# A change to a kernel

A Trainium2 kernel in raw Bass. Each change is traced through the code before it is run; then its result is given, and at the end why.

## The inputs

From the reference program:

~~~python
kernel_name = 'mk_audio_tower_d1_tok_audfeat1024_r4_1b0c00'
~~~

The reference program's inputs, by name, type and shape:

~~~text
x: float32 [16, 375, 256]
L0_tok_W: float32 [256, 768]
L0_tok_b: float32 [256]
L0_attn_Wi: float32 [768, 256]
L0_attn_conv_w: float32 [384, 1, 4]
L0_attn_conv_b: float32 [384]
L0_attn_Wg: float32 [768, 384]
L0_attn_bg: float32 [768]
L0_attn_forget_base: float32 [384]
L0_attn_Wo: float32 [256, 384]
L0_ffn_w1: float32 [1024, 256]
L0_ffn_b1: float32 [1024]
L0_ffn_w2: float32 [256, 1024]
L0_ffn_b2: float32 [256]
~~~

## The kernel

This version passes the check below. Parts that the changes do not touch are left out, as marked.

~~~python
from contextlib import ExitStack
import concourse.bass as bass
from concourse import mybir
ALU = mybir.AluOpType
ACT = mybir.ActivationFunctionType
F32 = mybir.dt.float32
F32R = mybir.dt.float32r
P = 128
NSEQ = 16
T_IN = 375
DIM = 256
SHIFTS = (0, 3, 6)
T = T_IN - SHIFTS[-1]
TP = T + 1
TT = 123
NT = T // TT
KX = DIM // P
HID = 384
KH = HID // P
FF = 1024
KF = FF // P
PART = ((0, 5), (5, 8))
LAST_PART = ((0, 3), (3, 6), (6, 8))
TAPS = 4
# ... lines 25 to 28 left out
S_CONVW, S_CONVB, S_BG, S_BASE, S_B1 = 0, 12, 15, 21, 24
S_COLS = 32
SP_STEPS = 20
BANK_FG = (7, 0, 1, 5, 6, 4)
BANK_T2 = (2, 3)
BANK_TOK = (7, 0, 1)
# ... lines 35 to 42 stand in the diff
BANK_FFN = 2
def need(eng, sem, value):
    if isinstance(value, int) and value <= 0:
        return
# ... lines 47 to 52 stand in the diff
    with ExitStack() as ctx:
        def sb(name, shape, dt=F32):
            return ctx.enter_context(nc.sbuf_tensor(name, shape, dt))
        def sem(name):
            return ctx.enter_context(nc.semaphore(name))
        ps = ctx.enter_context(nc.psum_tensor("ps", [P, 8, 512], F32))
        tok_wh, tok_wl = sb("tok_wh", [P, NJ, DIM], F32R), sb("tok_wl", [P, NJ, DIM], F32R)
        wi_h, wi_l = sb("wi_h", [P, KX, 2 * HID], F32R), sb("wi_l", [P, KX, 2 * HID], F32R)
        wg_h, wg_l = sb("wg_h", [P, KH, 2 * HID], F32R), sb("wg_l", [P, KH, 2 * HID], F32R)
        wo_h, wo_l = sb("wo_h", [P, KH, DIM], F32R), sb("wo_l", [P, KH, DIM], F32R)
        w1_sign = sb("w1_sign", [P, KX, FF], F32R)
        w2_sign = sb("w2_sign", [P, KF, DIM], F32R)
        stage_a, stage_b = sb("stage_a", [P, 2048]), sb("stage_b", [P, 2048])
        par = sb("par", [P, S_COLS])
        row = sb("row", [P, 2, DIM])
        alpha1 = sb("alpha1", [P, KF])
        alpha2 = sb("alpha2", [P, DIM])
# ... lines 70 to 73 left out
        ones = sb("ones", [P, P])
# ... lines 75 to 80 left out
        outb = sb("outb", [P, 2, NT, DIM])
        ffn_s = sb("ffn_s", [P, NT, DIM])
        xn1, xn2 = sb("xn1", [P, NT, DIM]), sb("xn2", [P, NT, DIM])
# ... lines 84 to 89 left out
        xb_h, xb_l = sb("xb_h", [P, KX, TP], F32R), sb("xb_l", [P, KX, TP], F32R)
        uc = sb("uc", [P, KH, T])
# ... lines 92 to 94 left out
        gate = sb("gate", [P, 2, KH, T])
        decay = sb("decay", [P, KH, T])
        beta = sb("beta", [P, KH, T])
        state = sb("state", [P, KH, T])
        y_h, y_l = sb("y_h", [P, KH, T], F32R), sb("y_l", [P, KH, T], F32R)
        g = sb("g", [P, KF, T])
        stage_c = g[:, :, :].rearrange("p a b -> p (a b)")[:, 0:KH * 2 * HID]
        g_h, g_l = sb("g_h", [P, KF, T], F32R), sb("g_l", [P, KF, T], F32R)
        in_x = [sem("in_x0"), sem("in_x1")]
        in_tok = [sem("in_tok0"), sem("in_tok1")]
        in_wi, in_wg, in_wo = sem("in_wi"), sem("in_wg"), sem("in_wo")
        in_w1, in_w2, in_par, in_row = sem("in_w1"), sem("in_w2"), sem("in_par"), sem("in_row")
        out_stored = [sem("out_stored0"), sem("out_stored1")]
        consts_ready, ident_zero, ident_ready, pads_ready = (
            sem("consts_ready"), sem("ident_zero"), sem("ident_ready"), sem("pads_ready"))
        w_hi, w_lo = sem("w_hi"), sem("w_lo")
        sp_step, sp_exp = sem("sp_step"), sem("sp_exp")
        sign_part, signs_ready = sem("sign_part"), sem("signs_ready")
        folded = sem("folded")
        abs_ready, alpha_sum, alpha_ready = sem("abs_ready"), sem("alpha_sum"), sem("alpha_ready")
        x_hi, x_split = sem("x_hi"), sem("x_split")
        tok_done, h_ready = sem("tok_done"), sem("h_ready")
# ... lines 117 to 119 left out
        xn1_ready, t1_done, xa_hi, xa_lo = sem("xn1_ready"), sem("t1_done"), sem("xa_hi"), sem("xa_lo")
        gi_done = sem("gi_done")
        tap0_ready, taps, u_hi, u_lo = sem("tap0_ready"), sem("taps"), sem("u_hi"), sem("u_lo")
        gate_ready = sem("gate_ready")
        fg_done, tanh_ready = sem("fg_done"), sem("tanh_ready")
        decay_ready, sq_ready, ln_ready, beta_ready = (
            sem("decay_ready"), sem("sq_ready"), sem("ln_ready"), sem("beta_ready"))
        v_ready, xt_ready, scanned, y_ready, y_hi, y_lo = (
            sem("v_ready"), sem("xt_ready"), sem("scanned"), sem("y_ready"), sem("y_hi"), sem("y_lo"))
        att_done, h2_ready = sem("att_done"), sem("h2_ready")
        xn2_ready, t2_done, xb_hi, xb_lo = sem("xn2_ready"), sem("t2_done"), sem("xb_hi"), sem("xb_lo")
        ff1_done, g_ready, g_hi, g_lo = sem("ff1_done"), sem("g_ready"), sem("g_hi"), sem("g_lo")
        ffn_done, ffn_scaled, outb_ready, out_ready = (
            sem("ffn_done"), sem("ffn_scaled"), sem("outb_ready"), sem("out_ready"))
        def raw(a):
            return a.bitcast(F32)
# ... lines 136 to 143 left out
        def exists(i):
            return not isinstance(i, int) or 0 <= i < NSEQ
        block = ctx.enter_context(nc.Block())
        @block.sync
        def _(sp_eng):
            def load(n, p):
                need(sp_eng, x_split, n - 1)
                sp_eng.dma_start(x_raw[:, p], xT[n]).then_inc(in_x[p], 16)
# ... lines 152 to 157 stand in the diff
                sp_eng.dma_start(stage_a[:, cols], wtokT[:, cols]).then_inc(in_tok[k], 16)
            sp_eng.dma_start(stage_b[:, 0:KX * 2 * HID], wiT).then_inc(in_wi, 16)
            load(1, 1)
            sp_eng.dma_start(stage_c[:, :], wgT).then_inc(in_wg, 16)
# ... lines 162 to 176 stand in the diff
            pool.memset(ones[:, :], 1.0).then_inc(consts_ready, 1)
            pool.memset(mhalf[:, :], -0.5).then_inc(consts_ready, 1)
            pool.memset(ln_bias[:, :], 0.25 * (1.0 + BETA_EPS)).then_inc(consts_ready, 1)
            for padded in (xa_h, xa_l, xb_h, xb_l):
                pool.memset(raw(padded[:, :, T:TP]), 0.0).then_inc(pads_ready, 1)
# ... lines 182 to 185 left out
            def split_x(n, p):
                pool.wait_ge(x_hi, n + 1)
                hi, lo = (x1_h, x1_l) if at(n, 1) else (x_h[:, :, :], x_l[:, :, :])
                pool.tensor_tensor(lo, x_raw[:, p], raw(hi), ALU.subtract).then_inc(x_split, 1)
            def rsqrt(n, which):
# ... lines 191 to 214 stand in the diff
            rsqrt(1, 0)
# ... lines 216 to 231 stand in the diff
        def _(act):
            act.dma_start(par[:, :], params).then_inc(in_par, 16)
            act.dma_start(row[:, :, :], rows.partition_broadcast(P)).then_inc(in_row, 16)
            act.wait_ge(sp_step, 2)
            act.activation(sp[:, 2], sp[:, 1], ACT.Exp, scale=-1.0).then_inc(sp_exp, 1)
# ... lines 237 to 242 stand in the diff
                    need(act, tok_done, 3 * n)
                dst = x1_h if at(n, 1) else x_h[:, :, :]
                act.activation(dst, x_raw[:, p], ACT.Copy).then_inc(x_hi, 1)
            x_part(0, 0)
            for k in (0, 1):
                js = slice(k * NJ // 2, (k + 1) * NJ // 2)
                hi_part(tok_wh[:, js], tok_raw[:, js], in_tok[k])
            x_part(1, 1)
            hi_part(wi_h[:, :, :].rearrange("p a b -> p (a b)"), stage_b[:, 0:KX * 2 * HID], in_wi)
            hi_part(wg_h[:, :, :].rearrange("p a b -> p (a b)"), stage_c[:, :], in_wg)
            def xa_parts(n, banks):
                for c in range(KX):
                    act.wait_ge(t1_done, 2 * n + c + 1)
# ... lines 256 to 263 stand in the diff
                        need(act, u_lo, 3 * n)
                    act.activation(uc[:, c], ps[:, BANK_U[c], 0:T], ACT.Identity,
                                   scale=par[:, S_CONVW + TAPS * c + 3:S_CONVW + TAPS * c + 4],
                                   bias=par[:, S_CONVB + c:S_CONVB + c + 1]).then_inc(tap0_ready, 1)
            def gate_gelu(n, p):
                for c in range(KH):
                    act.wait_ge(gi_done, 6 * n + KH + c + 1)
                    if c == 0:
                        need(act, y_ready, n - 1)
                    act.activation(gate[:, p, c], ps[:, BANK_GATE[c], 0:T], ACT.Gelu).then_inc(gate_ready, 1)
            def u_parts(n):
                need(act, fg_done, 6 * n)
# ... lines 276 to 283 stand in the diff
                    if m == KH:
                        need(act, y_lo, n)
                    dst = decay[:, m] if m < KH else state[:, m - KH]
                    act.activation(dst, ps[:, BANK_FG[m], 0:T], ACT.Tanh, scale=0.5,
                                   bias=half_bg[:, m:m + 1]).then_inc(tanh_ready, 1)
            def xb_parts(n, banks=BANK_T2):
                for c in range(KX):
                    act.wait_ge(t2_done, 2 * n + c + 1)
                    if c == 0:
                        need(act, ff1_done, 8 * n)
                    act.activation(xb_h[:, c, 0:T], ps[:, banks[c], 0:T], ACT.Copy).then_inc(xb_hi, 1)
# ... lines 295 to 306 stand in the diff
                act.wait_ge(ln_ready, n + 1)
                act.activation(beta[:, :, :], beta[:, :, :], ACT.Exp, scale=0.5).then_inc(beta_ready, 1)
            def ffn_gelu(n, half, chunks=None):
                for c in chunks or range(*parts(n)[half]):
# ... lines 311 to 317 stand in the diff
                act.wait_ge(g_ready, 8 * n + b)
# ... lines 319 to 375 stand in the diff
            for part in range(len(parts(n))):
                ffn_gelu(n, part)
                ffn_hi(n, part)
        @block.vector
        def _(dve):
            step = [0]
            def sp_op(ins):
                step[0] += 1
                ins.then_inc(sp_step, 1)
                dve.wait_ge(sp_step, step[0])
# ... lines 386 to 390 left out
            def softplus():
# ... lines 392 to 396 left out
                last = 9
                for k in range(last, 0, -1):
                    src = sp[:, 4] if k < last else sp[:, 5]
                    if k == last:
                        ins = dve.memset(sp[:, 5], 0.0)
# ... lines 402 to 412 left out
            def lo_part(k, dst, src, hi):
                dve.wait_ge(w_hi, k)
                dve.tensor_tensor(dst, src, raw(hi), ALU.subtract).then_inc(w_lo, 1)
            def flat(a):
                return a[:, :, :].rearrange("p a b -> p (a b)")
# ... lines 418 to 421 left out
            def signs(k, dst, stage, arrived):
                dve.wait_ge(arrived, 16)
                dve.tensor_scalar(dst, stage, 0.0, None, ALU.is_lt).then_inc(sign_part, 1)
                dve.wait_ge(sign_part, k)
                dve.scalar_tensor_tensor(out=dst, in0=stage, scalar=0.0, in1=raw(dst), op0=ALU.is_gt,
                                         op1=ALU.subtract).then_inc(signs_ready, 1)
            def add_tok(n, p):
                for t in range(NT):
                    dve.wait_ge(tok_done, 3 * n + t + 1)
                    if t == 0:
                        need(dve, outb_ready, n - 1)
                    dve.tensor_tensor(h[0:TT, p, t], ps[0:TT, BANK_TOK[t], 0:DIM], row[0:TT, 0],
# ... lines 434 to 440 stand in the diff
                dve.tensor_tensor(mo[0:TT, :, 0:2], st[:, :, 1:3], st[:, :, 4:6], ALU.add).then_inc(sums_ready[which], 1)
                dve.tensor_tensor(mo[0:TT, :, 2], st[:, :, 1], st[:, :, 4], ALU.subtract).then_inc(sums_ready[which], 1)
                dve.wait_ge(sums_ready[which], 2 * n + 2)
                dve.tensor_scalar(mo[0:TT, :, 3], mo[0:TT, :, 1], 1.0 / DIM, LN_EPS, ALU.mult,
                                  ALU.add).then_inc(terms_ready[which], 1)
                dve.scalar_tensor_tensor(out=mo[0:TT, :, 4], in0=mo[0:TT, :, 2], scalar=0.25, in1=mo[0:TT, :, 2],
                                         op0=ALU.mult, op1=ALU.mult).then_inc(terms_ready[which], 1)
                dve.tensor_scalar(mean[which][0:TT, :], mo[0:TT, :, 0], 0.5, None, ALU.mult).then_inc(
# ... lines 449 to 452 left out
            def norm(n, p, which, xn, ready, transposed):
                dve.wait_ge(rstd_ready[which], n + 1)
                need(dve, transposed, 2 * n)
                for t in range(NT):
                    dve.tensor_scalar(xn[0:TT, t], h[0:TT, p, t], mean[which][0:TT, t:t + 1],
                                      rstd[which][0:TT, t:t + 1], ALU.subtract, ALU.mult).then_inc(ready, 1)
            def xa_low(n, banks):
                for c in range(KX):
                    dve.wait_ge(xa_hi, 2 * n + c + 1)
                    dve.tensor_tensor(xa_l[:, c, 0:T], ps[:, banks[c], 0:T], raw(xa_h[:, c, 0:T]),
                                      ALU.subtract).then_inc(xa_lo, 1)
            def conv(n, delays):
# ... lines 465 to 474 left out
            def u_low(n):
                for c in range(KH):
                    dve.wait_ge(u_hi, 3 * n + c + 1)
                    dve.tensor_tensor(u_l[:, c, 0:T], uc[:, c], raw(u_h[:, c, 0:T]), ALU.subtract).then_inc(u_lo, 1)
            def input_term(n):
                dve.wait_ge(tanh_ready, 6 * n + 6)
                dve.scalar_tensor_tensor(out=state[:, :, :], in0=state[:, :, :], scalar=1.0, in1=uc[:, :, :],
                                         op0=ALU.add, op1=ALU.mult).then_inc(v_ready, 1)
            def xb_low(n, banks=BANK_T2):
                for c in range(KX):
                    dve.wait_ge(xb_hi, 2 * n + c + 1)
                    dve.tensor_tensor(xb_l[:, c, 0:T], ps[:, banks[c], 0:T], raw(xb_h[:, c, 0:T]),
                                      ALU.subtract).then_inc(xb_lo, 1)
            def scale_input(n):
                dve.wait_ge(v_ready, n + 1)
                dve.wait_ge(beta_ready, n + 1)
                dve.tensor_tensor(state[:, :, :], state[:, :, :], beta[:, :, :], ALU.mult).then_inc(xt_ready, 1)
            def recur(n):
                dve.wait_ge(xt_ready, n + 1)
                for c in range(KH):
                    dve.tensor_tensor_scan(state[:, c], decay[:, c], state[:, c], 0.0, ALU.mult,
                                           ALU.add).then_inc(scanned, 1)
            def gated(n, p):
                dve.wait_ge(scanned, 3 * n + 3)
                dve.wait_ge(gate_ready, 3 * n + 3)
                dve.tensor_tensor(state[:, :, :], state[:, :, :], gate[:, p], ALU.mult).then_inc(y_ready, 1)
            def y_low(n):
                dve.wait_ge(y_hi, n + 1)
                dve.tensor_tensor(y_l[:, :, :], state[:, :, :], raw(y_h[:, :, :]), ALU.subtract).then_inc(y_lo, 1)
            def ffn_low(n, half):
                a, b = parts(n)[half]
                dve.wait_ge(g_hi, 2 * n + half + 1)
                dve.tensor_tensor(g_l[:, a:b], g[:, a:b], raw(g_h[:, a:b]), ALU.subtract).then_inc(g_lo, 1)
            def add_att(n, p):
                banks = BANK_ATT_LAST if at(n, NSEQ - 1) else BANK_ATT
                for t in range(NT):
                    dve.wait_ge(att_done, 3 * n + t + 1)
                    dve.tensor_tensor(h[0:TT, p, t], h[0:TT, p, t], ps[0:TT, banks[t], 0:DIM],
                                      ALU.add).then_inc(h2_ready, 1)
                for t in range(NT):
                    dve.wait_ge(h2_ready, 3 * n + t + 1)
                    dve.bn_stats(stats[1][0:TT, t], h[0:TT, p, t]).then_inc(bn_ready[1], 1)
                moments(n, 1)
            def scale_ffn(n):
                dve.wait_ge(ffn_done, n + 1)
                need(dve, out_ready, n)
                prod = ps[0:TT, BANK_FFN:BANK_FFN + 2].rearrange("p b n -> p (b n)")
                for t in range(NT):
# ... lines 523 to 589 stand in the diff
                for k, (a, b) in enumerate(pairs):
                    ins = pe.matmul(acc, a, b, start=(first and k == 0), stop=(last and k == len(pairs) - 1))
                return ins
            def A(n):
                pe.wait_ge(x_split, n + 1)
                xs = (x1_h, x1_l) if at(n, 1) else (x_h, x_l)
                for t in range(NT):
                    if at(n, 1):
                        pe.wait_ge(h_ready, t + 1)
                    else:
                        need(pe, tanh_ready, 6 * (n - 1) + t + 1)
                    for j in range(NJ):
# ... lines 602 to 605 left out
                        ins = split_product(ps[0:TT, BANK_TOK[t], 0:DIM],
# ... lines 607 to 609 left out
            def transposes(n, xn, ready, banks, done):
                for t in range(NT):
                    pe.wait_ge(ready, 3 * n + t + 1)
                    for c in range(KX):
                        ins = pe.transpose(ps[:, banks[c], t * TT:(t + 1) * TT], xn[0:TT, t, c * P:(c + 1) * P],
                                           ident[0:TT, 0:TT])
                        if t == NT - 1:
                            ins.then_inc(done, 1)
            def B(n, prev):
                for m in range(2 * KH):
# ... lines 620 to 627 stand in the diff
                    f0 = HID + m * P if m < KH else (m - KH) * P
                    for k in range(KX):
                        wh, wl = wi_h[:, k, f0:f0 + P], wi_l[:, k, f0:f0 + P]
                        if m == 0:
                            pe.wait_ge(xa_lo, 2 * n + k + 1)
# ... lines 633 to 641 stand in the diff
                    for k in range(KH):
                        wh, wl = wg_h[:, k, m * P:(m + 1) * P], wg_l[:, k, m * P:(m + 1) * P]
                        if m == 0:
                            pe.wait_ge(u_lo, 3 * n + k + 1)
                        ins = split_product(ps[:, BANK_FG[m], 0:TP], [(wh, u_h[:, k]), (wl, u_h[:, k]), (wh, u_l[:, k])],
# ... lines 647 to 743 stand in the diff
def kernel(x, L0_tok_W, L0_tok_b, L0_attn_Wi, L0_attn_conv_w, L0_attn_conv_b, L0_attn_Wg, L0_attn_bg,
           L0_attn_forget_base, L0_attn_Wo, L0_ffn_w1, L0_ffn_b1, L0_ffn_w2, L0_ffn_b2):
    import numpy as np
    import concourse.bacc as bacc
    from concourse.bass_utils import run_bass_kernel_spmd
    def cols(v):
        return np.asarray(v).reshape(-1, P).T
# ... lines 751 to 769 left out
~~~

## The check

Each version is built for the chip and then run in the instruction-level simulator with its race detector on. The run must end, and the outputs must be finite and agree with the reference within bounds. A version can fail by a data race, a semaphore race, a deadlock, NaN or inf, wrong values, a read of memory that it has not written, or a refusal by the build. The simulator fills memory that was never written with NaN and refuses most reads of bytes that still belong to an earlier tile.

## Change 1, to the kernel above

~~~diff
--- before.py
+++ after.py
@@ -35,8 +35,10 @@
 BANK_E = (5, 6, 4, 2, 3, 1, 5, 6)
 BANK_T1 = (7, 0)
 BANK_T1_FIRST = (5, 6)
-BANK_ATT_LAST = (7, 0, 4)
+BANK_E_NEXT_LAST = (7, 0, 1, 2, 3, 5, 6, 4)
+BANK_ATT_LAST = (7, 0, 1)
 BANK_T2_LAST = (7, 0)
+BANK_FFN_LAST = (7, 0, 4)
 BANK_U = (7, 0, 1)
 BANK_GATE = (2, 3, 4)
 BANK_ATT = (5, 6, 4)
@@ -47,6 +49,8 @@
     eng.wait_ge(sem, value)
 def parts(n):
     return LAST_PART if at(n, NSEQ - 1) else PART
+def e_banks(n):
+    return BANK_E_NEXT_LAST if at(n, NSEQ - 2) else BANK_E
 def at(i, k):
     return isinstance(i, int) and i == k
 def tower(nc, xT, wtokT, wiT, wgT, woT, w1T, w2T, params, rows, out):
@@ -152,6 +156,10 @@
             def store(n, p):
                 need(sp_eng, out_ready, n + 1)
                 sp_eng.dma_start(out[n], outb[0:TT, p]).then_inc(out_stored[p], 16)
+            def store_tiles(n, p):
+                for t in range(NT):
+                    sp_eng.wait_ge(out_ready, n + 1 + t)
+                    sp_eng.dma_start(out[n][:, t], outb[0:TT, p, t]).then_inc(out_stored[p], 16)
             load(0, 0)
             for k in (0, 1):
                 cols = slice(k * NJ // 2 * DIM, (k + 1) * NJ // 2 * DIM)
@@ -162,15 +170,19 @@
             sp_eng.wait_ge(w_hi, 2)
             sp_eng.wait_ge(w_lo, 2)
             sp_eng.dma_start(stage_a[:, :], w1T).then_inc(in_w1, 16)
+            sp_eng.wait_ge(w_hi, 4)
+            sp_eng.wait_ge(w_lo, 3 + KH)
+            sp_eng.dma_start(stage_c[:, 0:KH * DIM], woT).then_inc(in_wo, 16)
+            sp_eng.dma_start(stage_b[:, :], w2T).then_inc(in_w2, 16)
             def body(i, p):
                 if exists(i + 2):
                     load(i + 2, p)
                 if exists(i - 1):
                     store(i - 1, 1 - p)
             steps(sp_eng, body)
-            store(NSEQ - 1, (NSEQ - 1) % 2)
-            for p in (0, 1):
-                sp_eng.wait_ge(out_stored[p], 16 * (NSEQ // 2))
+            store_tiles(NSEQ - 1, (NSEQ - 1) % 2)
+            sp_eng.wait_ge(out_stored[0], 16 * (NSEQ // 2))
+            sp_eng.wait_ge(out_stored[1], 16 * (NSEQ // 2 - 1 + NT))
         @block.gpsimd
         def _(pool):
             pool.memset(ident[:, :], 0.0).then_inc(ident_zero, 1)
@@ -191,24 +203,43 @@
                 pool.wait_ge(veps_ready[which], n + 1)
                 pool.tensor_tensor(rstd[which][0:TT, :], var_eps[which][0:TT, :], mhalf[0:TT, :],
                                    ALU.pow).then_inc(rstd_ready[which], 1)
+            def residual(n, p):
+                rsqrt(n, 1)
+                if not at(n, 0) and not at(n, 1):
+                    pool.wait_ge(out_stored[p], 8 * (n - p))
+                for t in range(NT):
+                    ins = pool.tensor_tensor(outb[0:TT, p, t], h[0:TT, p, t], row[0:TT, 1], ALU.add)
+                ins.then_inc(outb_ready, 1)
+            folds = []
+            def fold(k, stage, columns):
+                pool.wait_ge(abs_ready, k + 1)
+                half = KX * FF // 2
+                while half >= columns:
+                    pool.tensor_tensor(stage[:, 0:half], stage[:, 0:half], stage[:, half:2 * half],
+                                       ALU.add).then_inc(folded, 1)
+                    folds.append(half)
+                    if half > columns:
+                        pool.wait_ge(folded, len(folds))
+                    half //= 2
             def body(i, p):
+                if at(i, 1):
+                    residual(0, 0)
                 if exists(i + 1) and not at(i, 0):
                     rsqrt(i + 1, 0)
+                if at(i, 1):
+                    fold(1, stage_b, DIM)
                 if exists(i + 2):
                     split_x(i + 2, p)
-                rsqrt(i, 1)
-                if not at(i, 0) and not at(i, 1):
-                    pool.wait_ge(out_stored[p], 8 * (i - p))
-                for t in range(NT):
-                    ins = pool.tensor_tensor(outb[0:TT, p, t], h[0:TT, p, t], row[0:TT, 1], ALU.add)
-                ins.then_inc(outb_ready, 1)
+                if at(i, 0):
+                    fold(0, stage_a, FF)
+                else:
+                    residual(i, p)
                 if exists(i - 1):
                     finish(i - 1, 1 - p)
             def finish(n, p):
                 pool.wait_ge(outb_ready, n + 1)
                 pool.wait_ge(ffn_scaled, n + 1)
                 pool.tensor_tensor(outb[0:TT, p], outb[0:TT, p], ffn_s[0:TT], ALU.add).then_inc(out_ready, 1)
-            folds = 0
             split_x(0, 0)
             split_x(1, 1)
             rsqrt(0, 0)
@@ -216,16 +247,6 @@
             pool.wait_ge(tok_done, 6)
             for padded in (u_h, u_l):
                 pool.memset(raw(padded[:, :, T:TP]), 0.0).then_inc(pads_ready, 1)
-            for k, stage in enumerate((stage_a, stage_b)):
-                pool.wait_ge(abs_ready, k + 1)
-                half = KX * FF // 2
-                while half >= (FF, DIM)[k]:
-                    ins = pool.tensor_tensor(stage[:, 0:half], stage[:, 0:half], stage[:, half:2 * half], ALU.add)
-                    ins.then_inc(folded, 1)
-                    if half > (FF, DIM)[k]:
-                        folds += 1
-                        pool.wait_ge(folded, 1 + folds)
-                    half //= 2
             pool.wait_ge(in_row, 16)
             steps(pool, body)
         @block.scalar
@@ -237,6 +258,9 @@
             def hi_part(dst, src, arrived):
                 act.wait_ge(arrived, 16)
                 act.activation(dst, src, ACT.Copy).then_inc(w_hi, 1)
+            def magnitudes(k, stage):
+                act.wait_ge(signs_ready, k + 1)
+                act.activation(stage[:, :], stage[:, :], ACT.Abs).then_inc(abs_ready, 1)
             def x_part(n, p):
                 act.wait_ge(in_x[p], 8 * (n - p) + 16)
                 if not at(n, 1):
@@ -256,8 +280,8 @@
                     if c == 0:
                         need(act, gi_done, 6 * n)
                     act.activation(xa_h[:, c, 0:T], ps[:, banks[c], 0:T], ACT.Copy).then_inc(xa_hi, 1)
-            def last_tap(n):
-                for c in range(KH):
+            def last_tap(n, chunks=range(KH)):
+                for c in chunks:
                     act.wait_ge(gi_done, 6 * n + c + 1)
                     if c == 0:
                         need(act, v_ready, n)
@@ -276,8 +300,8 @@
                 for c in range(KH):
                     act.wait_ge(taps, 9 * n + 6 + c + 1)
                     act.activation(u_h[:, c, 0:T], uc[:, c], ACT.Copy).then_inc(u_hi, 1)
-            def gates_tanh(n):
-                for m in range(2 * KH):
+            def gates_tanh(n, ms=range(2 * KH)):
+                for m in ms:
                     act.wait_ge(fg_done, 6 * n + m + 1)
                     if m == 0:
                         need(act, scanned, 3 * n)
@@ -295,12 +319,17 @@
             def decays(n):
                 act.preload_act_table_set("natural_log_exp_and_others")
                 for c in range(KH):
+                    if at(n, 0):
+                        last_tap(1, [c])
                     act.wait_ge(tanh_ready, 6 * n + c + 1)
                     act.activation(decay[:, c], decay[:, c], ACT.Exp, scale=decay_c[:, c:c + 1],
                                    bias=decay_c[:, c:c + 1]).then_inc(decay_ready, 1)
-                act.wait_ge(decay_ready, 3 * n + 3)
-                need(act, xt_ready, n)
-                act.activation(beta[:, :, :], decay[:, :, :], ACT.Square).then_inc(sq_ready, 1)
+                if at(n, NSEQ - 1):
+                    xb_parts(n - 1)
+                else:
+                    act.wait_ge(decay_ready, 3 * n + 3)
+                    need(act, xt_ready, n)
+                    act.activation(beta[:, :, :], decay[:, :, :], ACT.Square).then_inc(sq_ready, 1)
                 act.wait_ge(sq_ready, n + 1)
                 act.activation(beta[:, :, :], beta[:, :, :], ACT.Ln, scale=-0.25,
                                bias=ln_bias[:, 0:1]).then_inc(ln_ready, 1)
@@ -311,7 +340,7 @@
                     act.wait_ge(ff1_done, 8 * n + c + 1)
                     if c == parts(n)[half][0]:
                         need(act, g_lo, 2 * n if at(n, NSEQ - 1) else 2 * n - 1 + half)
-                    act.activation(g[:, c], ps[:, BANK_E[c], 0:T], ACT.Gelu, scale=alpha1[:, c:c + 1],
+                    act.activation(g[:, c], ps[:, e_banks(n)[c], 0:T], ACT.Gelu, scale=alpha1[:, c:c + 1],
                                    bias=par[:, S_B1 + c:S_B1 + c + 1]).then_inc(g_ready, 1)
             def ffn_hi(n, half):
                 a, b = parts(n)[half]
@@ -319,57 +348,72 @@
                 need(act, ffn_done, n)
                 act.activation(g_h[:, a:b], g[:, a:b],
                                ACT.Copy).then_inc(g_hi, 1)
+            def y_part_chunk(n, c):
+                act.wait_ge(y_ready, n + 1 + c)
+                if c == 0:
+                    act.wait_ge(att_done, 3 * n)
+                act.activation(y_h[:, c], state[:, c], ACT.Copy).then_inc(y_hi, 1)
             def y_part(n):
                 act.wait_ge(y_ready, n + 1)
                 need(act, att_done, 3 * n)
                 act.activation(y_h[:, :, :], state[:, :, :], ACT.Copy).then_inc(y_hi, 1)
             act.wait_ge(in_par, 16)
-            xa_parts(0, BANK_T1)
-            act.wait_ge(w_hi, 4)
-            act.wait_ge(w_lo, 4)
-            act.dma_start(stage_c[:, 0:KH * DIM], woT).then_inc(in_wo, 16)
-            act.dma_start(stage_b[:, :], w2T).then_inc(in_w2, 16)
+            xa_parts(0, BANK_T1_FIRST)
             last_tap(0)
             gate_gelu(0, 0)
             xa_parts(1, BANK_T1_FIRST)
             u_parts(0)
-            act.wait_ge(sp_step, SP_STEPS)
-            for k, stage in enumerate((stage_a, stage_b)):
-                act.wait_ge(signs_ready, k + 1)
-                act.activation(stage[:, :], stage[:, :], ACT.Abs).then_inc(abs_ready, 1)
+            hi_part(wo_h[:, :, :].rearrange("p a b -> p (a b)"), stage_c[:, 0:KH * DIM], in_wo)
+            def first(i, p):
+                gates_tanh(0)
+                act.wait_ge(sp_step, SP_STEPS)
+                decays(0)
+                u_parts(1)
+                gate_gelu(1, 1)
+                y_part(0)
+                x_part(2, 0)
+                magnitudes(0, stage_a)
+            def last(i, p):
+                n = NSEQ - 1
+                gates_tanh(n, range(KH))
+                decays(n)
+                gates_tanh(n, range(KH, 2 * KH))
+                ffn_gelu(n - 1, 0, range(0, 3))
+                y_part_chunk(n, 0)
+                ffn_gelu(n - 1, 0, range(3, 4))
+                y_part_chunk(n, 1)
+                ffn_gelu(n - 1, 0, range(4, 5))
+                y_part_chunk(n, 2)
+                ffn_hi(n - 1, 0)
+                ffn_gelu(n - 1, 1)
+                ffn_hi(n - 1, 1)
             def body(i, p):
+                if at(i, 0):
+                    return first(i, p)
+                if at(i, NSEQ - 1):
+                    return last(i, p)
                 gates_tanh(i)
-                if exists(i - 1):
+                if at(i, 1):
+                    magnitudes(1, stage_b)
+                    decays(i)
                     xb_parts(i - 1)
-                decays(i)
-                if at(i, 1):
-                    act.wait_ge(w_lo, 5)
-                    act.wait_ge(alpha_ready, 2)
-                if at(i, 0):
-                    hi_part(wo_h[:, :, :].rearrange("p a b -> p (a b)"), stage_c[:, 0:KH * DIM], in_wo)
-                if exists(i - 1):
-                    ffn_gelu(i - 1, 0, range(0, 4))
-                if exists(i + 1) and not at(i, 0):
-                    xa_parts(i + 1, BANK_T1)
-                if exists(i - 1):
-                    ffn_gelu(i - 1, 0, range(4, 5))
-                if at(i, NSEQ - 1):
-                    y_part(i)
-                if exists(i - 1):
-                    ffn_hi(i - 1, 0)
-                    ffn_gelu(i - 1, 1)
-                if not at(i, NSEQ - 1):
-                    y_part(i)
-                if exists(i + 1):
-                    last_tap(i + 1)
-                if exists(i - 1):
-                    ffn_hi(i - 1, 1)
-                if exists(i + 1):
-                    gate_gelu(i + 1, 1 - p)
+                    act.wait_ge(w_lo, 4 + KH)
+                    act.wait_ge(alpha_ready, 1)
+                else:
+                    xb_parts(i - 1)
+                    decays(i)
+                ffn_gelu(i - 1, 0, range(0, 4))
+                xa_parts(i + 1, BANK_T1)
+                ffn_gelu(i - 1, 0, range(4, 5))
+                ffn_hi(i - 1, 0)
+                ffn_gelu(i - 1, 1)
+                y_part(i)
+                last_tap(i + 1)
+                ffn_hi(i - 1, 1)
+                gate_gelu(i + 1, 1 - p)
                 if exists(i + 2):
                     x_part(i + 2, p)
-                if exists(i + 1):
-                    u_parts(i + 1)
+                u_parts(i + 1)
             steps(act, body)
             n = NSEQ - 1
             xb_parts(n, BANK_T2_LAST)
@@ -434,7 +478,6 @@
                                       ALU.add).then_inc(h_ready, 1)
                     dve.wait_ge(h_ready, 3 * n + t + 1)
                     dve.bn_stats(stats[0][0:TT, t], h[0:TT, p, t]).then_inc(bn_ready[0], 1)
-                moments(n, 0)
             def moments(n, which):
                 st, mo = stats[which][0:TT], moment[which]
                 dve.wait_ge(bn_ready[which], 3 * n + 3)
@@ -523,67 +566,131 @@
                     ins = dve.tensor_tensor(ffn_s[0:TT, t], prod[:, t * DIM:(t + 1) * DIM], alpha2[0:TT, :],
                                             ALU.mult)
                 ins.then_inc(ffn_scaled, 1)
+            def wg_low(k):
+                cols = slice(k * 2 * HID, (k + 1) * 2 * HID)
+                lo_part(4, wg_l[:, k], stage_c[:, cols], wg_h[:, k])
             dve.wait_ge(in_row, 16)
             add_tok(0, 0)
+            moments(0, 0)
             norm(0, 0, 0, xn1, xn1_ready, t1_done)
-            lo_part(4, flat(wg_l), stage_c[:, :], flat(wg_h))
             add_tok(1, 1)
-            xa_low(0, BANK_T1)
+            wg_low(0)
+            xa_low(0, BANK_T1_FIRST)
+            moments(1, 0)
+            wg_low(1)
             norm(1, 1, 0, xn1, xn1_ready, t1_done)
+            wg_low(2)
             conv(0, (1, 2, 3))
             u_low(0)
             xa_low(1, BANK_T1_FIRST)
             softplus()
-            signs(1, flat(w1_sign), stage_a[:, :], in_w1)
-            signs(2, flat(w2_sign), stage_b[:, :], in_w2)
+            lo_part(5, flat(wo_l), stage_c[:, 0:KH * DIM], flat(wo_h))
+            def first(i, p):
+                signs(1, flat(w1_sign), stage_a[:, :], in_w1)
+                input_term(0)
+                conv(1, (1, 2, 3))
+                scale_input(0)
+                u_low(1)
+                recur(0)
+                gated(0, 0)
+                y_low(0)
+                signs(2, flat(w2_sign), stage_b[:, :], in_w2)
+            def last(i, p):
+                n = NSEQ - 1
+                for c in range(KH):
+                    dve.wait_ge(decay_ready, 3 * n + c + 1)
+                    ins = dve.tensor_tensor(beta[:, c], decay[:, c], decay[:, c], ALU.mult)
+                ins.then_inc(sq_ready, 1)
+                xb_low(n - 1)
+                def input_chunk(c):
+                    dve.wait_ge(tanh_ready, 6 * n + KH + c + 1)
+                    dve.scalar_tensor_tensor(out=state[:, c], in0=state[:, c], scalar=1.0, in1=uc[:, c],
+                                             op0=ALU.add, op1=ALU.mult).then_inc(v_ready, 1)
+                def scale_chunk(c):
+                    if c == 0:
+                        dve.wait_ge(beta_ready, n + 1)
+                    dve.wait_ge(v_ready, n + 1 + c)
+                    dve.tensor_tensor(state[:, c], state[:, c], beta[:, c], ALU.mult).then_inc(xt_ready, 1)
+                def scan_chunk(c):
+                    dve.wait_ge(xt_ready, n + 1 + c)
+                    dve.tensor_tensor_scan(state[:, c], decay[:, c], state[:, c], 0.0, ALU.mult,
+                                           ALU.add).then_inc(scanned, 1)
+                def gated_chunk(c):
+                    dve.wait_ge(scanned, 3 * n + 1 + c)
+                    if c == 0:
+                        dve.wait_ge(gate_ready, 3 * n + 3)
+                    dve.tensor_tensor(state[:, c], state[:, c], gate[:, p, c], ALU.mult).then_inc(y_ready, 1)
+                def low_chunk(c):
+                    dve.wait_ge(y_hi, n + 1 + c)
+                    dve.tensor_tensor(y_l[:, c], state[:, c], raw(y_h[:, c]), ALU.subtract).then_inc(y_lo, 1)
+                input_chunk(0)
+                input_chunk(1)
+                scale_chunk(0)
+                scale_chunk(1)
+                scan_chunk(0)
+                input_chunk(2)
+                gated_chunk(0)
+                scan_chunk(1)
+                scale_chunk(2)
+                gated_chunk(1)
+                scan_chunk(2)
+                low_chunk(0)
+                gated_chunk(2)
+                low_chunk(1)
+                low_chunk(2)
+                ffn_low(n - 1, 0)
+                ffn_low(n - 1, 1)
+                add_att(n, p)
+                norm(n, p, 1, xn2, xn2_ready, t2_done)
+                scale_ffn(n - 1)
             def body(i, p):
+                if at(i, 0):
+                    return first(i, p)
+                if at(i, NSEQ - 1):
+                    return last(i, p)
                 input_term(i)
-                if exists(i - 1):
-                    xb_low(i - 1)
-                if exists(i + 1) and not at(i, 0):
-                    add_tok(i + 1, 1 - p)
+                if at(i, 1):
+                    add_att(0, 0)
+                    norm(0, 0, 1, xn2, xn2_ready, t2_done)
+                    dve.wait_ge(alpha_sum, 1)
+                    dve.tensor_scalar(alpha1[:, :], ps[:, BANK_ATT[2], 0:2 * KF:2], 1.0 / DIM, None,
+                                      ALU.mult).then_inc(alpha_ready, 1)
+                xb_low(i - 1)
+                add_tok(i + 1, 1 - p)
+                moments(i + 1, 0)
                 scale_input(i)
-                if exists(i + 1) and not at(i, 0):
-                    norm(i + 1, 1 - p, 0, xn1, xn1_ready, t1_done)
+                norm(i + 1, 1 - p, 0, xn1, xn1_ready, t1_done)
                 recur(i)
-                if exists(i + 1) and not at(i, 0):
-                    xa_low(i + 1, BANK_T1)
+                xa_low(i + 1, BANK_T1)
                 gated(i, p)
-                if at(i, NSEQ - 1):
-                    y_low(i)
-                if exists(i - 1):
-                    ffn_low(i - 1, 0)
-                if at(i, 0):
-                    lo_part(5, flat(wo_l), stage_c[:, 0:KH * DIM], flat(wo_h))
-                if at(i, 0):
-                    dve.wait_ge(alpha_sum, 1)
-                    dve.tensor_scalar(alpha1[:, :], ps[:, 5, 0:2 * KF:2], 1.0 / DIM, None,
-                                      ALU.mult).then_inc(alpha_ready, 1)
-                    dve.wait_ge(alpha_sum, 2)
-                    dve.tensor_scalar(alpha2[:, :], ps[:, 6, 0:DIM], 1.0 / FF, None, ALU.mult).then_inc(alpha_ready, 1)
-                if not at(i, NSEQ - 1):
-                    y_low(i)
-                if exists(i + 1):
-                    conv(i + 1, (1,))
-                if exists(i - 1):
-                    ffn_low(i - 1, 1)
-                if exists(i + 1):
-                    conv(i + 1, (2, 3))
-                    u_low(i + 1)
+                ffn_low(i - 1, 0)
+                y_low(i)
+                conv(i + 1, (1,))
+                ffn_low(i - 1, 1)
+                conv(i + 1, (2, 3))
+                u_low(i + 1)
                 add_att(i, p)
                 norm(i, p, 1, xn2, xn2_ready, t2_done)
-                if exists(i - 1):
-                    scale_ffn(i - 1)
+                if at(i, 1):
+                    dve.wait_ge(alpha_sum, 2)
+                    dve.tensor_scalar(alpha2[:, :], ps[:, BANK_FFN + 1, DIM:2 * DIM], 1.0 / FF, None,
+                                      ALU.mult).then_inc(alpha_ready, 1)
+                    dve.wait_ge(alpha_ready, 2)
+                scale_ffn(i - 1)
             steps(dve, body)
             n = NSEQ - 1
+            p = n % 2
             xb_low(n, BANK_T2_LAST)
             for part in range(len(parts(n))):
                 ffn_low(n, part)
-            scale_ffn(n)
             dve.wait_ge(outb_ready, n + 1)
-            dve.wait_ge(ffn_scaled, n + 1)
-            p = n % 2
-            dve.tensor_tensor(outb[0:TT, p], outb[0:TT, p], ffn_s[0:TT], ALU.add).then_inc(out_ready, 1)
+            dve.wait_ge(out_ready, n)
+            for t in range(NT):
+                dve.wait_ge(ffn_done, n + 1 + t)
+                dve.tensor_tensor(ffn_s[0:TT, t], ps[0:TT, BANK_FFN_LAST[t], 0:DIM], alpha2[0:TT, :],
+                                  ALU.mult).then_inc(ffn_scaled, 1)
+                dve.wait_ge(ffn_scaled, n + 1 + t)
+                dve.tensor_tensor(outb[0:TT, p, t], outb[0:TT, p, t], ffn_s[0:TT, t], ALU.add).then_inc(out_ready, 1)
         @block.tensor
         def _(pe):
             def split_product(acc, pairs, first=True, last=True):
@@ -620,8 +727,8 @@
                     held = {2: 5, 3: 3, 4: 4, 5: 2}
                     if exists(prev) and m in held:
                         pe.wait_ge(g_ready, 8 * prev + held[m] + 1)
-                    if at(n, 0) and m == 2:
-                        pe.wait_ge(h_ready, 6)
+                    if at(n, 0) and m < KH:
+                        pe.wait_ge(h_ready, NT + m + 1)
                     if at(n, 1) and m in (0, 1, 2, 5):
                         pe.wait_ge(tanh_ready, m + 1)
                     bank = BANK_U[m] if m < KH else BANK_GATE[m - KH]
@@ -633,9 +740,12 @@
                         ins = split_product(ps[:, bank, 0:TP], [(wh, xa_h[:, k]), (wl, xa_h[:, k]), (wh, xa_l[:, k])],
                                             k == 0, k == KX - 1)
                     ins.then_inc(gi_done, 1)
-            def C(n):
-                for m in range(2 * KH):
-                    if m >= KH:
+            def C(n, ms=range(2 * KH)):
+                for m in ms:
+                    if at(n, 1):
+                        if m == 2 * KH - 1:
+                            pe.wait_ge(gate_ready, 6)
+                    elif m >= KH:
                         need(pe, h2_ready, 3 * (n - 1) + (m - KH) + 1)
                     if at(n, 0) and m == KH:
                         pe.wait_ge(xa_lo, 4)
@@ -647,97 +757,122 @@
                                             k == 0, k == KH - 1)
                     ins.then_inc(fg_done, 1)
             def D(n, prev):
-                pe.wait_ge(y_lo, n + 1)
-                banks = BANK_ATT
-                if at(n, NSEQ - 1):
-                    banks = BANK_ATT_LAST
-                    pe.wait_ge(g_ready, 8 * prev + 3)
-                for t in range(NT):
-                    if exists(prev) and t < 2 and not at(n, NSEQ - 1):
+                banks = BANK_ATT_LAST if at(n, NSEQ - 1) else BANK_ATT
+                for t in range(NT):
+                    if at(n, 0):
+                        pe.wait_ge(tanh_ready, 6 + KH + t + 1)
+                    elif at(n, NSEQ - 1):
+                        pe.wait_ge(g_ready, 8 * prev + t + 1)
+                    elif t < 2:
                         pe.wait_ge(g_ready, 8 * prev + 7 + t)
-                    if exists(n + 1) and t == 2:
+                    else:
                         pe.wait_ge(gate_ready, 3 * (n + 1) + 3)
-                    pairs = []
                     for k in range(KH):
+                        if t == 0 and (k == 0 or at(n, NSEQ - 1)):
+                            pe.wait_ge(y_lo, n + 1 + k)
                         yh, yl = (y[:, k, t * TT:(t + 1) * TT] for y in (y_h, y_l))
-                        pairs += [(yh, wo_h[:, k]), (yh, wo_l[:, k]), (yl, wo_h[:, k])]
-                    split_product(ps[0:TT, banks[t], 0:DIM], pairs).then_inc(att_done, 1)
+                        ins = split_product(ps[0:TT, banks[t], 0:DIM],
+                                            [(yh, wo_h[:, k]), (yh, wo_l[:, k]), (yl, wo_h[:, k])],
+                                            k == 0, k == KH - 1)
+                    ins.then_inc(att_done, 1)
             def E(n, half):
                 for c in range(*parts(n)[half]):
-                    if c == 0:
-                        pe.wait_ge(xb_lo, 2 * n + 2)
-                    if c < 3 and exists(n + 1):
+                    if at(n, 0) and c == 2:
+                        pe.wait_ge(alpha_ready, 1)
+                    if at(n, NSEQ - 2):
+                        held = {0: 1, 1: 2, 2: 3, 5: 4, 6: 5, 7: 6}
+                        if c in held:
+                            pe.wait_ge(tanh_ready, 6 * (n + 1) + held[c])
+                    elif c < 3 and exists(n + 1):
                         pe.wait_ge(tanh_ready, 6 * (n + 1) + 4 + c)
                     if at(n, NSEQ - 1) and c == 3:
                         pe.wait_ge(ffn_scaled, n)
-                    if c >= 6:
+                    if c >= 6 and not at(n, NSEQ - 2):
                         pe.wait_ge(g_ready, 8 * n + c - 5)
-                    pairs = []
                     for k in range(KX):
+                        if c == 0:
+                            pe.wait_ge(xb_lo, 2 * n + k + 1)
                         w = w1_sign[:, k, c * P:(c + 1) * P]
-                        pairs += [(w, xb_h[:, k]), (w, xb_l[:, k])]
-                    split_product(ps[:, BANK_E[c], 0:TP], pairs).then_inc(ff1_done, 1)
+                        ins = split_product(ps[:, e_banks(n)[c], 0:TP], [(w, xb_h[:, k]), (w, xb_l[:, k])],
+                                            k == 0, k == KX - 1)
+                    ins.then_inc(ff1_done, 1)
+            def ffn_pairs(t, a, b):
+                return [(gp[:, c, t * TT:(t + 1) * TT], w2_sign[:, c]) for c in range(a, b) for gp in (g_h, g_l)]
             def F(n):
                 if exists(n + 2):
                     pe.wait_ge(gate_ready, 3 * (n + 2) + 2)
-                if at(n, NSEQ - 1):
-                    pe.wait_ge(g_ready, 8 * n + 5)
+                if at(n, 0):
+                    pe.wait_ge(folded, 4)
+                    pe.matmul(ps[:, BANK_FFN + 1, DIM:2 * DIM], ones[:, :], stage_b[:, 0:DIM], start=True,
+                              stop=True).then_inc(alpha_sum, 1)
                 prod = ps[0:TT, BANK_FFN:BANK_FFN + 2].rearrange("p b n -> p (b n)")
                 for t in range(NT):
                     for k, (a, b) in enumerate(parts(n)):
                         if t == 0:
                             pe.wait_ge(g_lo, 2 * n + k + 1)
-                        pairs = [(gp[:, c, t * TT:(t + 1) * TT], w2_sign[:, c])
-                                 for c in range(a, b) for gp in (g_h, g_l)]
-                        ins = split_product(prod[:, t * DIM:(t + 1) * DIM], pairs, a == 0, b == KF)
+                        ins = split_product(prod[:, t * DIM:(t + 1) * DIM], ffn_pairs(t, a, b), a == 0, b == KF)
                 ins.then_inc(ffn_done, 1)
+            def F_last(n):
+                for k, (a, b) in enumerate(parts(n)):
+                    pe.wait_ge(g_lo, 2 * n + k + 1)
+                    for t in range(NT):
+                        ins = split_product(ps[0:TT, BANK_FFN_LAST[t], 0:DIM], ffn_pairs(t, a, b), a == 0, b == KF)
+                        if b == KF:
+                            ins.then_inc(ffn_done, 1)
             A(0)
             A(1)
             pe.wait_ge(ident_ready, 1)
-            pe.wait_ge(h_ready, 5)
-            transposes(0, xn1, xn1_ready, BANK_T1, t1_done)
+            transposes(0, xn1, xn1_ready, BANK_T1_FIRST, t1_done)
             pe.wait_ge(w_lo, 3)
             pe.wait_ge(pads_ready, 4)
             B(0, -1)
             transposes(1, xn1, xn1_ready, BANK_T1_FIRST, t1_done)
-            pe.wait_ge(w_lo, 4)
+            pe.wait_ge(w_lo, 3 + KH)
             pe.wait_ge(pads_ready, 6)
             def body(i, p):
+                if at(i, 0):
+                    C(0)
+                    B(1, -1)
+                    return
+                if at(i, NSEQ - 1):
+                    C(i, range(KH))
+                    pe.wait_ge(ffn_scaled, i - 1)
+                    transposes(i - 1, xn2, xn2_ready, BANK_T2, t2_done)
+                    C(i, range(KH, 2 * KH))
+                    E(i - 1, 0)
+                    E(i - 1, 1)
+                    D(i, i - 1)
+                    F(i - 1)
+                    return
                 C(i)
-                if exists(i - 1):
-                    need(pe, ffn_scaled, i - 1)
-                    transposes(i - 1, xn2, xn2_ready, BANK_T2, t2_done)
-                if exists(i + 1) and not at(i, 0):
-                    A(i + 1)
-                if exists(i - 1):
-                    E(i - 1, 0)
-                if exists(i + 1) and not at(i, 0):
-                    transposes(i + 1, xn1, xn1_ready, BANK_T1, t1_done)
-                if exists(i - 1):
-                    E(i - 1, 1)
-                if exists(i + 1):
-                    B(i + 1, i - 1)
-                if at(i, 0):
+                if at(i, 1):
+                    pe.wait_ge(w_lo, 4 + KH)
+                    D(0, -1)
+                    A(2)
                     pe.wait_ge(consts_ready, 3)
                     pe.wait_ge(folded, 1)
+                    pe.wait_ge(h2_ready, 3)
                     for c in range(KF):
-                        ins = pe.matmul(ps[:, 5, 2 * c:2 * c + 2], stage_a[:, c * P:(c + 1) * P], ones[:, 0:2],
-                                        start=True, stop=True)
+                        ins = pe.matmul(ps[:, BANK_ATT[2], 2 * c:2 * c + 2], stage_a[:, c * P:(c + 1) * P],
+                                        ones[:, 0:2], start=True, stop=True)
                     ins.then_inc(alpha_sum, 1)
-                    pe.wait_ge(folded, 4)
-                    pe.matmul(ps[:, 6, 0:DIM], ones[:, :], stage_b[:, 0:DIM], start=True,
-                              stop=True).then_inc(alpha_sum, 1)
-                    pe.wait_ge(w_lo, 5)
-                    pe.wait_ge(alpha_ready, 2)
+                    transposes(0, xn2, xn2_ready, BANK_T2, t2_done)
+                else:
+                    pe.wait_ge(ffn_scaled, i - 1)
+                    transposes(i - 1, xn2, xn2_ready, BANK_T2, t2_done)
+                    A(i + 1)
+                E(i - 1, 0)
+                transposes(i + 1, xn1, xn1_ready, BANK_T1, t1_done)
+                E(i - 1, 1)
+                B(i + 1, i - 1)
                 D(i, i - 1)
-                if exists(i - 1):
-                    F(i - 1)
+                F(i - 1)
             steps(pe, body)
             n = NSEQ - 1
             transposes(n, xn2, xn2_ready, BANK_T2_LAST, t2_done)
             for part in range(len(parts(n))):
                 E(n, part)
-            F(n)
+            F_last(n)
 def chunked(a, k):
     import numpy as np
     return np.ascontiguousarray(a.reshape(k, P, a.shape[1]).transpose(1, 0, 2).reshape(P, k * a.shape[1]))
~~~

### Trace

1. Hunks in order.
- Constants: `BANK_ATT_LAST` becomes (7,0,1). `BANK_FFN_LAST`, `BANK_E_NEXT_LAST` and `e_banks` are new.
- SP: `store_tiles`; the woT and w2T loads move here from ACT, gated by w_hi 4 and w_lo 6; the final out_stored counts change.
- Pool: `fold` moves into bodies 0 and 1, and `residual(0, 0)` into body 1.
- ACT: `magnitudes`, chunked `last_tap`, `gates_tanh` and `y_part_chunk`, separate `first`/`last`. The last Square leaves ACT.
- DVE: wg_l is split in three, `moments` is called separately, `first`/`last` are added, alpha1 and alpha2 are read in body 1, and the tail works per tile.
- PE: `C` is split; `D`, `E` and `F` get new waits; alpha matmuls go to bank 4 and to bank 3 columns 256:512; `F_last` is added.

2. Weight counters. w_hi: tok 2, wi 3, wg 4, wo 5. w_lo: 3 before wg, then `wg_low` gives 4, 5, 6, and wo gives 7. `wait_ge(w_lo, 3 + KH)` is 6 and `4 + KH` is 7, so both match. Does woT overwrite stage_c too early? SP waits for w_hi 4 and w_lo 6, after both readers of wgT. stage_b's wi readers are covered by the same waits. g aliases stage_c, and its first Gelu follows ACT's `act.wait_ge(w_lo, 4 + KH)`.

3. Prologue PSUM. Both transposes now use banks 5,6. Is transpose 1 early? `B(0)` first waits for xa_lo 1 and 2, so `xa_low(0)` has read both banks. `B(0)` writes banks 7,0,1 behind h_ready 4, 5, 6, the three `add_tok(1)` reads. `moments(1,0)` follows `xa_low(0)`, which needs only PE's transpose 0 and ACT's copy; no cycle with Pool's `rsqrt(1,0)`.

4. Body 0. ACT runs `gates_tanh(0)`, then `decays(0)` with `last_tap(1,[c])`, waiting for gi_done 7 to 9 and, at c=0, v_ready 1. PE's `B(1)` needs tanh_ready 1, 2, 3, 6, already issued on ACT. DVE's `input_term(0)` supplies v_ready before `conv(1)`. `scale_input(0)` needs beta_ready 1, which precedes `u_parts(1)` on ACT. The order advances without a cycle.

5. Body 1, first part. `C(1)` writes bank 4 at m=5 after gate_ready 6. `D(0)` uses banks 5,6,4 after tanh_ready 10, 11, 12. `A(2)` uses 7,0,1 after 7, 8, 9. The alpha1 matmuls use bank 4 after h2_ready 3, the end of `add_att(0)`'s reads, and E's c=2 waits for alpha_ready 1 before rewriting bank 4. That reuse is ordered.

6. Folds. Stage_a folds once (1024), folded 1. Stage_b folds 1024, 512, 256, with waits on folded 2 and 3 and a final value of 4. Pool does `residual(0,0)` first, which lets DVE's `norm(0,0,1,...)` proceed, then `rsqrt(2,0)`. Both are fed by DVE in that order.

7. alpha2 in `F(0)`. PE issues `pe.matmul(ps[:, BANK_FFN + 1, DIM:2 * DIM], ... ).then_inc(alpha_sum, 1)`. BANK_FFN is 2, so this is bank 3, columns 256:512. `prod` flattens banks 2 and 3 to 1024 columns: t=0 is bank 2 at 0:256, t=1 bank 2 at 256:512, t=2 bank 3 at 0:256. The bytes are disjoint from alpha2, but the bank is the same.

8. Is DVE's alpha2 read ordered with the t=2 matmuls? DVE: `dve.wait_ge(alpha_sum, 2)`, then `dve.tensor_scalar(alpha2[:, :], ps[:, BANK_FFN + 1, DIM:2 * DIM], ...)`. After the alpha matmul PE waits only for g_lo 1 and 2 in `F(0)`. Both come from `ffn_low(0,0)` and `ffn_low(0,1)`, which stand earlier in DVE's queue than the read. PE has no wait on alpha_ready 2 before bank 3 is written at t=2. Conversely, DVE waits for ffn_done 1 only in `scale_ffn(0)`, after the alpha2 read. Neither side waits for the other.

9. Can they meet in time? The read follows `add_att(1,1)` and `norm(1,1,1,...)`, which need att_done 6 from `D(1)`, directly ahead of `F(0)` on PE. F's t=0 and t=1 run 16 products each before t=2's 16, while DVE does adds, bn_stats, moments, the Pool round trip and norm. Overlap is open. The Trainium skill's PSUM page states that a TensorE write and a VectorE read in one bank and quadrant collide even at disjoint columns, and that guarding must be by bank × quadrant. Partitions 0:123 and 0:128 share all four quadrants. The removed code had alpha in banks 5 and 6, with PE waiting for `alpha_ready, 2` before `D`; that wait is gone.

10. Accumulation bits there: the t=2 start clears bank 3's bits, not alpha2's data, and alpha2 is one complete matmul. The values survive; only the concurrency is at fault.

11. Middle trip, i=7: `E(6)` c=5 writes bank 1 after transposes(8) waited for xn1_ready, hence after `add_tok(8)`. `B(8,6)` is held by g_ready as before. `D(7)` waits for g_ready 55, 56 and gate_ready 27. Banks 5, 6, 4 close.

12. Body 15. `E(14)` banks are 7,0,1,2,3,5,6,4. Tanh waits 91, 92, 93 and 94, 95, 96 match FG banks 7,0,1,5,6,4; banks 2,3 are freed by xb_lo. `D(15)` writes 7,0,1 after g_ready 113, 114, 115. y_lo goes 15 to 16, 17, 18, matching `n + 1 + k`. v_ready, xt_ready, y_ready and y_hi also start at 15. sq_ready becomes 16 from DVE, after ACT's own 15. ACT's xb copy precedes its sq_ready wait and DVE's squares precede `xb_low(14)`; no cycle.

13. Tail. `F_last` uses 7,0,4, freed by xb_lo and by the first g_lo part. g_lo reaches 31, 32, 33. out_ready is 15 from Pool, then 16, 17, 18 from DVE behind `dve.wait_ge(out_ready, n)`. out_stored[1] ends at 7 + 3 DMAs, 160, as `NSEQ // 2 - 1 + NT` says; out_stored[0] ends at 128.

14. Weighing. Counters, slots and the last trip hold. The single fault is bank 3 in body 1: PE's t=2 products of `F(0)` against DVE's alpha2 read, unordered in both directions. Its bytes are disjoint, so it fails only if the check treats PSUM by bank, which the named bank conflict suggests. The forecast is a PSUM bank race, with some chance of passing if only bytes are compared.

Verdict before the run: it fails with a data race (chance of passing: 35 in 100).

### Result

The version failed with a data race.

~~~text
PsumBankConflict: PSUM bank conflict (core 0): DVE READ(ps) and the earlier PE WRITE(ps) both use PSUM bank 3, partitions 0-31, and nothing orders them: the earlier instruction is PE instruction #545 and engine DVE is only synchronized with PE instructions through #497.
Prior Instruction I-2424 :  PE Matmult out=[dt.float32@ps_set+1536:[[4096, 123], [1, 256]]] in=[dt.float32r@w2_sign_set+1792:[[2048, 128], [1, 256]], dt.float32r@g_l_set+2829:[[2952, 128], [1, 123]]] start_tensor_calc=False stop_tensor_calc=True tile_size=(128, 128) tile_position=(0, 0)  update:S[ffn_done]++1
Current Instruction I-1269 : DVE TensorScalarPtr wait:S[alpha_sum]>=2 out=[dt.float32@alpha2_set:[[256, 128], [1, 256]]] in=[dt.float32@ps_set+1792:[[4096, 128], [1, 256]], 0.0009765625] op0=AluOpType.mult reverse0=False op1=AluOpType.bypass reverse1=False apply_transpose=False is_tensor_scalar_addr=False is_scalar_tensor_tensor=False is_tensor_tensor_scan=False negate_second_output=False  update:S[alpha_ready]++1
~~~

## Trying a fix

Steps 8 and 9 found it: I-1269 is DVE's `alpha2` read, and I-2424, PE #545, is the last t=2 product of `F(0)`, both in bank 3. DVE is synchronized with PE only through #497. PE must await `alpha_ready` 2 before t=2.

~~~diff
--- before.py
+++ after.py
@@ -808,4 +808,6 @@
                 prod = ps[0:TT, BANK_FFN:BANK_FFN + 2].rearrange("p b n -> p (b n)")
                 for t in range(NT):
+                    if at(n, 0) and t == NT - 1:
+                        pe.wait_ge(alpha_ready, 2)
                     for k, (a, b) in enumerate(parts(n)):
                         if t == 0:
~~~

The `alpha2` read's increment now precedes every t=2 write, while `alpha_sum` 2 still puts the alpha matmul before that read. The new risk is a cycle, but the read needs only `D(1)`, Pool's fold and rsqrt, and that matmul, all ahead of the wait. t=0 and t=1 stay in bank 2. No counter changes. A fault later in the run, hidden until now, is the main remaining risk; a pass is likely. Chance of passing: 88 in 100.

The patched version passed the check.

The run confirms that the one wait orders PE's t=2 writes behind DVE's read; the patched version was not run on a chip. It cures the fault and gives up the overlap of t=2 in `F(0)`, and of the PE work queued behind it, with DVE's work up to that read. The forecast's "must" is too strong: by the printed code a DVE wait for `ffn_done` 1 before the read would also order the pair, since the sums survive the t=2 writes as step 10 says; that version was not run. The forecast's "needs only" is too narrow: `need(dve, transposed, 2 * n)` also requires t2_done 2, from `transposes(0, ...)`, likewise earlier on PE. Pool's `rsqrt(1, 1)` also stands behind `split_x(3, 1)`, which waits for ACT's `x_part(3, 1)`; the PE work that ACT awaits up to there is ahead of the new wait too.

## Why change 1 failed

PSUM is to be guarded by bank × quadrant, as the Trainium skill's PSUM page states, so disjoint columns give no protection. Before the change the column sums lay in banks 5 and 6, and PE waited for `alpha_ready` 2 before `D`. A chip would be harmed whenever the two overlap: that page measured such pairs raising `PSUM_COLLISION`, with readers mostly getting wrong data.

The trace in hindsight. Steps 7 to 9 decided it, and they hold. Step 14's doubt, "fails only if the check treats PSUM by bank", is settled: the checker does. Step 9's "Overlap is open" is settled only as far as missing order; the message shows no timing. Step 2's tok and wi counts and step 4's conv rest partly on left-out lines. The patched version leaves the lines of steps 11 to 13 without a new wait on those trips, and it passed, so no second fault showed behind the first.

To carry over. When a one-off PSUM result is parked in unused columns of a bank that a later matmul stream also writes, check by bank × quadrant that the other engine's read and those writes are ordered: one of the two must wait for the other's completion, disjoint columns notwithstanding.
